# A change to a kernel

A Trainium2 kernel in raw Bass. Each change is traced through the code before it is run; then its result is given, and at the end why.

## The inputs

The reference program's inputs, by name, type and shape:

~~~text
x: float32 [2048, 512]
adj: float32 [2048, 2048]
L0_gnn_W_seq: float32 [512, 512]
L0_gnn_a1: float32 [32]
L0_gnn_a2: float32 [32]
L0_gnn_W_out: float32 [512, 512]
L0_gnn_b_out: float32 [512]
L0_ffn_gate: float32 [8, 512]
L0_ffn_corr_bias: float32 [8]
L0_ffn_w1: float32 [8, 256, 256]
L0_ffn_w2: float32 [8, 256, 256]
L0_ffn_fc1_w: float32 [256, 512]
L0_ffn_fc2_w: float32 [512, 256]
L0_ffn_up_w: float32 [2048, 512]
L0_ffn_down_w: float32 [512, 2048]
~~~

## The kernel

This version passes the check below. Parts that the changes do not touch are left out, as marked.

~~~python
from contextlib import ExitStack
import concourse.bass as bass
from concourse import mybir
f32 = mybir.dt.float32
f16 = mybir.dt.float16
f8 = mybir.dt.float8e4
f32r = mybir.dt.float32r
u8 = mybir.dt.uint8
u32 = mybir.dt.uint32
ALU = mybir.AluOpType
ACT = mybir.ActivationFunctionType
AX = mybir.AxisListType
P = 128
N = 2048
D = 512
H = 16
DH = D // H
T = N // P
KD = D // P
W1 = DH + 1
WD = 2 * W1
WV = 2 * WD
IC = 1024
IT = IC // P
NIC = N // IC
MB = 4
POOL_T = 12
AB = 3
UNITS = H * NIC
DVE_J = 7
E, LAT, INTER, SH = 8, 256, 256, 2048
TC = 512
NC_ = N // TC
TT = TC // P
KL, KI, FS = LAT // P, INTER // P, SH // P
EPS = 1e-5
ALPHA = 0.2
STEEP = 2.0 ** 60
ONE8, NEG8 = 56, 184
VTOP = 2.0 ** 14
def build(nc, x, adjT, w_seq, a1, a2, w_out, b_out, gateT, corr, w1T, w2T, fc1T, fc2T, upT, downT,
          ident_in, lower_in, out):
    s1_dram = nc.dram_tensor("s1_rows", (H, N), f32, kind="Internal").ap()
    x1_dram = nc.dram_tensor("x1_rows", (N, D), f32, kind="Internal").ap()
    w_dram = nc.dram_tensor("expert_weight_rows", (E, N), f32, kind="Internal").ap()
    ctx = ExitStack()
    with ctx:
        def sem(name):
            return ctx.enter_context(nc.semaphore(name))
        bank = [ctx.enter_context(nc.psum_tensor(f"bank{i}", [P, 512], f32)) for i in range(8)]
        SB0 = -(-nc.sbuf_base // 32) * 32
        def place(name, off, shape, dt=f32):
            return nc.alloc_sbuf_tensor_at(name, [P] + shape, dt, offset=SB0 + 4 * off)[:]
        WORDS = (nc.sbuf_usable_end - SB0) // 4
        O_ARENA = T * H * W1
        hid_t = place("hid", 0, [O_ARENA])
        arena = place("arena", O_ARENA, [WORDS - O_ARENA])
        def at(off, words, dt=f32):
            v = arena[:, off - O_ARENA:off - O_ARENA + words]
            return v if dt == f32 else v.bitcast(dt)
        O_ADJ, O_V, O_M, O_VS, O_VT, O_S1B, O_SUM = O_ARENA, 16640, 24832, 41216, 43328, 44384, 46432
        O_SMALL = O_SUM + 4 * IT * WD
        adj8 = at(O_ADJ, 8192, f8).rearrange("p (j i) -> p j i", j=T)
        adjw = at(O_ADJ, 8192, u32).rearrange("p (j i) -> p j i", j=T)
        x_sb = at(O_M, 8192).rearrange("p (t d) -> p t d", t=T)
        xnT = at(O_M + 8192, 8192).rearrange("p (k n) -> p k n", k=KD)
        m8 = at(O_M, 16384, f8).rearrange("p (b j i) -> p b j i", b=MB, j=T)
        mu8 = at(O_M, 16384, u8).rearrange("p (b j i) -> p b j i", b=MB, j=T)
        mw = at(O_M, 16384, u32).rearrange("p (b j i) -> p b j i", b=MB, j=T)
        adj_in = hid_t[:, 0:AB * N].rearrange("p (b i) -> p b i", b=AB)
        wseq_sb = hid_t[:, AB * N:AB * N + KD * D].rearrange("p (k n) -> p k n", k=KD)
        hid = hid_t.rearrange("p (t h c) -> p t h c", t=T, h=H)
        v_sb = at(O_V, T * D).rearrange("p (t d) -> p t d", t=T)
        vs = at(O_VS, 2112, f16).rearrange("p (b j c) -> p b j c", b=2, j=T)
        count = at(O_VS, N)
        wa_tmp = at(O_VS, 2 * KD * D).rearrange("p (s k h d) -> p s k h d", s=2, k=KD, h=H)
        vtmp = at(O_VT, 1056).rearrange("p (j c) -> p j c", j=T)
        s1b = at(O_S1B, 2048).rearrange("p (b i) -> p b i", b=NIC)
        sums = at(O_SUM, 2 * IT * WD).rearrange("p (b t c) -> p b t c", b=2, t=IT)
        scaled = at(O_SUM + 2 * IT * WD, 2 * IT * WD).rearrange("p (b t c) -> p b t c", b=2, t=IT)
        sT = at(O_SUM, N)[0:2 * H, :]
        top = [O_SMALL]
        def small(words, dt=f32):
            top[0] += words
            assert top[0] <= WORDS
            return at(top[0] - words, words, dt)
        ident = small(P)
        ones = small(P)
        ones16 = small(P // 2, f16)
        flag8 = small(N // 4, u8)
        flagw = flag8.bitcast(u32)
        s_nat = small(T * 2 * H).rearrange("p (t s) -> p t s", t=T)
        bval = small(T * H).rearrange("p (t h) -> p t h", t=T)
        nval = small(T * H).rearrange("p (t h) -> p t h", t=T)
        zval = small(T * H).rearrange("p (t h) -> p t h", t=T)
        zneg = small(T * H).rearrange("p (t h) -> p t h", t=T)
        neg_s2 = small(H * T).rearrange("p (h t) -> p h t", h=H)
        step_bias = small(H * T).rearrange("p (h t) -> p h t", h=H)
        bias_now = small(2 * T).rearrange("p (b t) -> p b t", b=2)
        coef = small(H * T * 2).rearrange("p (h t c) -> p h t c", h=H, t=T)
        wa = small(KD * 2 * H).rearrange("p (k s) -> p k s", k=KD)
        a_sb = small(2 * DH).rearrange("p (s d) -> p s d", s=2)
        stat6 = small(T * 6).rearrange("p (t c) -> p t c", t=T)
        mv = small(T * 2).rearrange("p (t c) -> p t c", t=T)
        std = small(T)
        rstd = small(T)
        vmx = small(T)
        tops = small(H + 1)
        topr = small(H + 1)
        gfac = small(2)
        x_loaded = [sem(f"x_loaded{g}") for g in range(4)]
        adj_loaded = [sem(f"adj_loaded{g}") for g in range(AB)]
        consts_loaded, wseq_loaded = sem("consts_loaded"), sem("wseq_loaded")
        dve_step, act_step = sem("dve_step"), sem("act_step")
        wa_ready, var_ready, std_ready, xn_ready = sem("wa_ready"), sem("var_ready"), sem("std_ready"), sem("xn_ready")
        xt_in_psum, xt_copied, seq_in_psum, v_copied = sem("xt_in_psum"), sem("xt_copied"), sem("seq_in_psum"), sem("v_copied")
        s_in_psum = sem("s_in_psum")
        s_copied, st_in_psum, st_copied, s1_stored = sem("s_copied"), sem("st_in_psum"), sem("st_copied"), sem("s1_stored")
# ... lines 119 to 123 left out
        SEQ_BANK = [bank[2], bank[3], bank[5], bank[6]]
        DEG_BANK = [bank[0], bank[1], bank[7], bank[4]]
        def setup_loads(sp):
            for g in range(4):
                sp.dma_start(x_sb[:, 4 * g:4 * g + 4, :],
                             x[512 * g:512 * g + 512, :].rearrange("(t p) d -> p t d", p=P)
                             ).then_inc(x_loaded[g], 16)
            for g in range(4):
                sp.wait_ge(x_loaded[g], 16)
            for n in range(T):
                if n >= AB:
                    sp.wait_ge(adj_cast, n - AB + 1)
                sp.dma_start(adj_in[:, n % AB, :], adjT[n * P:(n + 1) * P, :]).then_inc(adj_loaded[n % AB], 16)
        def setup_act(act):
            act.dma_start(ident, ident_in[:, :]).then_inc(consts_loaded, 16)
            act.dma_start(a_sb[:, 0, :], a1[None, :].to_broadcast([P, DH])).then_inc(consts_loaded, 16)
            act.dma_start(a_sb[:, 1, :], a2[None, :].to_broadcast([P, DH])).then_inc(consts_loaded, 16)
            act.dma_start(wseq_sb, w_seq.rearrange("(k p) n -> p k n", p=P)).then_inc(wseq_loaded, 16)
            def copy_xt(g):
                for t in range(4 * g, 4 * g + 4):
                    act.wait_ge(xt_in_psum, t + 1)
                    nc.scalar.copy(xnT[:, :, t * P:(t + 1) * P],
                                   bank[t % 2][:, :].rearrange("p (k n) -> p k n", k=KD)).then_inc(xt_copied, 1)
            def copy_v(*tiles):
                for t in tiles:
                    act.wait_ge(seq_in_psum, t + 1)
                    nc.scalar.copy(v_sb[:, t, :], SEQ_BANK[t % 4][:, :]).then_inc(v_copied, 1)
            def root(g):
                act.wait_ge(var_ready, g + 1)
                nc.scalar.activation(std[:, 4 * g:4 * g + 4], std[:, 4 * g:4 * g + 4], ACT.Sqrt).then_inc(std_ready, 1)
            root(0)
            for g in range(4):
                copy_xt(g)
                if g == 0:
                    root(1)
                copy_v(g)
                if g < 2:
                    root(g + 2)
            for c in range(4):
                act.wait_ge(st_in_psum, c + 1)
                nc.scalar.copy(sT[:, c * 512:(c + 1) * 512], bank[4 + 3 * (c % 2)][0:2 * H, :]).then_inc(st_copied, 1)
            act.wait_ge(st_copied, 4)
            act.dma_start(s1_dram[:, :], sT[0:H, :]).then_inc(s1_stored, 16)
            act.wait_ge(expin_ready, 1)
            nc.scalar.activation(coef.rearrange("p h t c -> p t h c")[:, :, :, 0], zval, ACT.Exp)
            nc.scalar.activation(coef.rearrange("p h t c -> p t h c")[:, :, :, 1], zneg, ACT.Exp)
            nc.scalar.activation(bval, nval, ACT.Exp).then_inc(act_step, 1)
            act.wait_ge(act_step, 1)
            nc.scalar.activation(nval, nval, ACT.Exp, scale=ALPHA).then_inc(exp_ready, 1)
            act.wait_ge(s1_stored, 16)
            for k in range(2):
                act.dma_start(s1b[:, k, :], s1_dram[0:1, k * IC:(k + 1) * IC].to_broadcast([P, IC])).then_inc(s1_staged[k], 16)
            return copy_v
        def setup_pool(pool):
            nc.gpsimd.memset(ones, 1.0)
            nc.gpsimd.memset(ones16, 1.0).then_inc(ones_ready, 1)
            def largest(n):
                cols = (slice(0, H), slice(H, H + 1))[n]
                pool.wait_ge(tops_ready, n + 1)
                nc.gpsimd.partition_all_reduce(topr[:, cols], tops[:, cols], P, bass.bass_isa.ReduceOp.max).then_inc(topr_ready, 1)
            pool.wait_ge(wseq_loaded, 16)
            pool.wait_ge(consts_loaded, 48)
            for k in range(2):
                last = nc.gpsimd.tensor_tensor(wa_tmp[:, k].rearrange("p k h d -> p (k h) d"),
                                               wseq_sb.rearrange("p k (h d) -> p (k h) d", d=DH),
                                               a_sb[:, k:k + 1, :].to_broadcast([P, KD * H, DH]), ALU.mult)
            last.then_inc(wa_step, 1)
            half = DH // 2
            steps = 1
            rows = wa_tmp.rearrange("p s k h d -> p (s k h) d")
            while half > 1:
                pool.wait_ge(wa_step, steps)
                nc.gpsimd.tensor_tensor(rows[:, :, 0:half], rows[:, :, 0:half], rows[:, :, half:2 * half],
                                        ALU.add).then_inc(wa_step, 1)
                steps += 1
                half //= 2
            pool.wait_ge(wa_step, steps)
            for k in range(2):
                last = nc.gpsimd.tensor_tensor(wa[:, :, k * H:(k + 1) * H], wa_tmp[:, k, :, :, 0], wa_tmp[:, k, :, :, 1], ALU.add)
            last.then_inc(wa_ready, 1)
            pool.wait_ge(wa_ready, 1)
            for t in range(1, POOL_T):
                pool.wait_ge(adj_cast, t + 1)
                if t > 1:
                    pool.wait_ge(counted, t - 1)
                nc.gpsimd.tensor_tensor(count, adj8[:, 0, :] if t == 1 else count, adj8[:, t, :], ALU.add).then_inc(counted, 1)
                if t == 5:
                    largest(0)
            largest(1)
        def setup_dve(dve):
            steps = [0]
            def step(ins):
                steps[0] += 1
                ins.then_inc(dve_step, 1)
                dve.wait_ge(dve_step, steps[0])
            def layer_norm(g):
                dve.wait_ge(x_loaded[g], 16)
                tiles = range(4 * g, 4 * g + 4)
                for t in tiles:
                    last = nc.vector.bn_stats(stat6[:, t, :], x_sb[:, t, :])
                step(last)
                for t in tiles:
                    last = nc.vector.bn_aggr(mv[:, t, :], stat6[:, t, :])
                step(last)
                nc.vector.tensor_scalar(std[:, 4 * g:4 * g + 4], mv[:, 4 * g:4 * g + 4, 1], EPS, None,
                                        ALU.add).then_inc(var_ready, 1)
                dve.wait_ge(std_ready, g + 1)
                step(nc.vector.reciprocal(rstd[:, 4 * g:4 * g + 4], std[:, 4 * g:4 * g + 4]))
                for t in tiles:
                    nc.vector.tensor_scalar(x_sb[:, t, :], x_sb[:, t, :], mv[:, t, 0:1], rstd[:, t:t + 1],
                                            ALU.subtract, ALU.mult).then_inc(xn_ready, 1)
            def cast_adjacency(*tiles):
                for t in tiles:
                    dve.wait_ge(adj_loaded[t % AB], 16 * (t // AB + 1))
                    nc.vector.tensor_scalar(adj8[:, t, :], adj_in[:, t % AB, :], -1.0, None, ALU.mult,
                                            saturate=False).then_inc(adj_cast, 1)
            def largest_v(*tiles):
                for t in tiles:
                    dve.wait_ge(v_copied, t + 1)
                    last = nc.vector.reduce_max(vmx[:, t:t + 1], v_sb[:, t, :], AX.X, apply_absolute_value=True)
                return last
            for g in range(4):
                layer_norm(g)
            cast_adjacency(0, 1, 2, 3, 4, 5)
            dve.wait_ge(s_in_psum, 1)
            nc.vector.tensor_copy(s_nat, bank[0][:, :].rearrange("p (t s) -> p t s", t=T)).then_inc(s_copied, 1)
            dve.wait_ge(s_copied, 1)
            nc.vector.reduce_max(tops[:, 0:H], s_nat[:, :, H:].rearrange("p t h -> p h t"), AX.X).then_inc(tops_ready, 1)
            nc.vector.tensor_scalar(neg_s2, s_nat[:, :, H:].rearrange("p t h -> p h t"), -1.0, None, ALU.mult)
            nc.vector.tensor_scalar(step_bias, s_nat[:, :, H:].rearrange("p t h -> p h t"), STEEP, None, ALU.mult)
            dve.wait_ge(topr_ready, 1)
            topb = topr[:, None, 0:H].to_broadcast([P, T, H])
            step(nc.vector.tensor_tensor(zval, s_nat[:, :, 0:H], topb, ALU.add))
            step(nc.vector.tensor_scalar(zneg, zval, -(1 - ALPHA), 0.0, ALU.mult, ALU.min))
            step(nc.vector.tensor_scalar(zval, zval, 1 - ALPHA, 0.0, ALU.mult, ALU.min))
            nc.vector.tensor_tensor(nval, s_nat[:, :, H:], topb, ALU.subtract).then_inc(expin_ready, 1)
            cast_adjacency(6, 7)
            largest_v(0, 1, 2, 3)
            def scale_columns():
                step(largest_v(14, 15))
                nc.vector.reduce_max(tops[:, H:H + 1], vmx, AX.X).then_inc(tops_ready, 1)
                dve.wait_ge(topr_ready, 2)
                step(nc.vector.tensor_scalar(gfac[:, 0:1], topr[:, H:H + 1], 1.0, 1 / VTOP, ALU.max, ALU.mult))
                step(nc.vector.reciprocal(gfac[:, 1:2], gfac[:, 0:1]))
                dve.wait_ge(exp_ready, 1)
                step(nc.vector.tensor_scalar(bval, bval, gfac[:, 1:2], None, ALU.mult))
                nc.vector.tensor_scalar(nval, nval, gfac[:, 1:2], -1.0, ALU.mult, ALU.mult).then_inc(bn_ready, 1)
            def apply_empty_rows(chunks):
                for c in chunks:
                    words = slice(c * P, (c + 1) * P)
                    dve.wait_ge(deg_in_psum, c + 1)
                    step(nc.vector.tensor_scalar(flag8[:, c * 512:(c + 1) * 512], DEG_BANK[c][:, :], 0.0, float(NEG8),
                                                 ALU.is_equal, ALU.mult))
                    step(nc.vector.tensor_tensor(adjw[:, :, words], adjw[:, :, words],
                                                 flagw[:, None, words].to_broadcast([P, T, P]), ALU.bitwise_or))
            return cast_adjacency, largest_v, scale_columns, apply_empty_rows
        def setup_pe(pe):
            def transpose(g):
                for t in range(4 * g, 4 * g + 4):
                    pe.wait_ge(xn_ready, t + 1)
                    if t >= 2:
                        pe.wait_ge(xt_copied, t - 1)
                    for k in range(KD):
                        last = nc.tensor.transpose(bank[t % 2][:, k * P:(k + 1) * P], x_sb[:, t, k * P:(k + 1) * P], ident)
                    last.then_inc(xt_in_psum, 1)
            def project(*tiles):
                for t in tiles:
                    pe.wait_ge(xt_copied, t + 1)
                    if t >= 4:
                        pe.wait_ge(v_copied, t - 3)
                    for k in range(KD):
                        last = nc.tensor.matmul(SEQ_BANK[t % 4][:, :], xnT[:, k, t * P:(t + 1) * P], wseq_sb[:, k, :],
                                                start=(k == 0), stop=(k == KD - 1))
                    last.then_inc(seq_in_psum, 1)
            def scores(c):
                pe.wait_ge(xt_copied, 4 * c + 4)
                if c >= 2:
                    pe.wait_ge(st_copied, c - 1)
                for k in range(KD):
                    last = nc.tensor.matmul(bank[4 + 3 * (c % 2)][0:2 * H, :], wa[:, k, :], xnT[:, k, c * 512:(c + 1) * 512],
                                            start=(k == 0), stop=(k == KD - 1))
                last.then_inc(st_in_psum, 1)
            def degrees(*chunks):
                for c in chunks:
                    nc.tensor.matmul(DEG_BANK[c][:, :], ones, count[:, c * 512:(c + 1) * 512], start=True, stop=False)
                    for t in range(POOL_T, T):
                        last = nc.tensor.matmul(DEG_BANK[c][:, :], ones16, adj8[:, t, c * 512:(c + 1) * 512],
                                                start=False, stop=(t == T - 1))
                    last.then_inc(deg_in_psum, 1)
# ... lines 313 to 358 left out
        def small_at(name, shape, dt=f32):
            words = 1
            for s in shape:
                words *= s
            top[0] += -(-words // 8) * 8
            assert top[0] <= WORDS
            return place(name, top[0] - -(-words // 8) * 8, shape, dt)
# ... lines 366 to 373 left out
        RT = 8
# ... lines 375 to 381 left out
        GT = 4
        WT_BANK = [bank[6], bank[6], bank[7], bank[6]]
        EARLY = 12
        LAGX, LAGG = 3, 5
        c2_loaded, wo_loaded, up_loaded, down_loaded = (sem(n) for n in ("c2_loaded", "wo_loaded", "up_loaded", "down_loaded"))
# ... lines 387 to 396 left out
        PAIRS = H // 2
        prod_ready, hi_copied, lo_ready, vtmp_free = sem("prod_ready"), sem("hi_copied"), sem("lo_ready"), sem("vtmp_free")
        dve_compared, act_compared, own_masked = sem("dve_compared"), sem("act_compared"), sem("own_masked")
        m_ready, unit_in_psum, sums_ready, sums_free = sem("m_ready"), sem("unit_in_psum"), sem("sums_ready"), sem("sums_free")
        act_passed, pe_passed = sem("act_passed"), sem("pe_passed")
        bias_copied, scaled_step = sem("bias_copied"), sem("scaled_step")
        GROUPS = [(0, 3), (3, 3), (6, 2)]
        GROUP_OF = [(g, i - GROUPS[g][0]) for i in range(IT) for g in [min(i // 3, 2)]]
        with nc.Block() as block:
            @block.sync
            def _(sp):
                setup_loads(sp)
                def stage_s1(p, k):
                    sp.dma_start(s1b[:, k % 2, :],
                                 s1_dram[bass.ds(2 * p + k // 2, 1), (k % 2) * IC:(k % 2 + 1) * IC].to_broadcast([P, IC])
                                 ).then_inc(s1_staged[k % 2], 16)
                def body(p, last):
                    for k in range(4):
                        if not (last and k >= 2):
                            sp.wait_ge(dve_compared, 4 * p + k + 1)
                            sp.wait_ge(act_compared, 4 * p + k + 1)
                            stage_s1(p + (k + 2) // 4, (k + 2) % 4)
                with sp.Fori(0, PAIRS - 1) as p:
                    body(p, False)
                body(PAIRS - 1, True)
                sp.wait_ge(unit_in_psum, UNITS - 3)
                sp.dma_start(wo_sb, w_out.rearrange("(k p) n -> p k n", p=P)).then_inc(wo_loaded, 16)
                sp.dma_start(ident2, ident_in[:, :]).then_inc(c2_loaded, 16)
                sp.dma_start(bout_sb[0:1, :], b_out[None, :]).then_inc(c2_loaded, 16)
                sp.dma_start(corr_sb, corr[None, :].to_broadcast([P, E])).then_inc(c2_loaded, 16)
                sp.dma_start(lower_sb.rearrange("p e f -> p (e f)"), lower_in[None, :].to_broadcast([P, E * E])).then_inc(c2_loaded, 16)
                sp.dma_start(gate_sb, gateT.rearrange("(k p) e -> p k e", p=P)).then_inc(c2_loaded, 16)
                for t in range(2):
                    sp.dma_start(xr[:, t, :], x[t * P:(t + 1) * P, :]).then_inc(xr_loaded[t], 16)
            @block.scalar
            def _(act):
                copy_v = setup_act(act)
                def compare(p, k):
                    b = k // 2
                    if k % 2 == 0:
                        nc.scalar.copy(bias_now[:, b, :], step_bias[:, 2 * p + b, :]).then_inc(bias_copied, 1)
                        act.wait_ge(bias_copied, 2 * p + b + 1)
                    act.wait_ge(s1_staged[k % 2], 32 * p + 16 * (k // 2 + 1))
                    act.sem_inc(act_passed, 1)
                    for j in range(DVE_J, T):
                        last = nc.scalar.activation(m8[:, k, j, :], s1b[:, k % 2, :], ACT.Sigmoid,
                                                    bias=bias_now[:, b, j:j + 1], scale=STEEP, saturate=False)
                    last.then_inc(act_compared, 1)
                def split_high(p, b):
                    act.wait_ge(prod_ready, 2 * p + b + 1)
                    nc.scalar.copy(vs[:, b, :, 0:WD], vtmp).then_inc(hi_copied, 1)
                def body(p, last):
                    for k in range(4):
                        act.wait_ge(unit_in_psum, 4 * p + k + 1)
                        if not last:
                            if k % 2:
                                split_high(p + 1, k // 2)
                            compare(p + 1, k)
# ... lines 455 to 467 left out
                act.wait_ge(c2_loaded, 80)
                act.wait_ge(lo_ready, H)
                act.wait_ge(unit_in_psum, UNITS - 2)
                nc.scalar.copy(wo_parts[:, 0, :, :], wo_sb)
                nc.scalar.copy(bout_parts[0:1, 0, :], bout_sb[0:1, :]).then_inc(wo_high, 1)
            @block.vector
            def _(dve):
                cast_adjacency, largest_v, scale_columns, apply_empty_rows = setup_dve(dve)
                def compare(p, k):
                    dve.wait_ge(s1_staged[k % 2], 32 * p + 16 * (k // 2 + 1))
                    for j in range(DVE_J):
                        last = nc.vector.tensor_scalar(mu8[:, k, j, :], s1b[:, k % 2, :],
                                                       neg_s2[:, 2 * p + k // 2, j:j + 1], float(ONE8), ALU.is_gt, ALU.mult)
                    last.then_inc(dve_compared, 1)
                def mask_own(p, k):
                    cols = slice((k % 2) * IC // 4, (k % 2 + 1) * IC // 4)
                    dve.wait_ge(dve_compared, 4 * p + k + 1)
                    nc.vector.tensor_tensor(mw[:, k, 0:DVE_J, :], mw[:, k, 0:DVE_J, :], adjw[:, 0:DVE_J, cols],
                                            ALU.bitwise_and).then_inc(own_masked, 1)
                def mask_acts(p, k):
                    cols = slice((k % 2) * IC // 4, (k % 2 + 1) * IC // 4)
                    dve.wait_ge(act_compared, 4 * p + k + 1)
                    dve.wait_ge(own_masked, 4 * p + k + 1)
                    nc.vector.tensor_tensor(mw[:, k, DVE_J:, :], mw[:, k, DVE_J:, :], adjw[:, DVE_J:, cols],
                                            ALU.bitwise_and).then_inc(m_ready, 1)
                def collect(p, k):
                    dve.wait_ge(sums_free, 4 * p + k + 1)
                    for g, (t0, n) in enumerate(GROUPS):
                        last = nc.vector.reduce_sum(
                            sums[:, k % 2, t0:t0 + n, :],
                            bank[3 * (k % 2) + g][:, 0:n * WV].rearrange("p (t s c) -> p t c s", t=n, s=2), AX.X)
                    last.then_inc(sums_ready, 1)
                def split_low():
                    dve.wait_ge(wo_high, 1)
                    nc.vector.tensor_tensor(wo_parts[:, 1, :, :], wo_sb, wo_parts[:, 0, :, :].bitcast(f32), ALU.subtract)
                    nc.vector.tensor_tensor(bout_parts[0:1, 1, :], bout_sb[0:1, :], bout_parts[0:1, 0, :].bitcast(f32),
                                            ALU.subtract)
                    nc.vector.tensor_scalar(ones_r[0:1, :], ident2[0:1, :], 0.0, 1.0, ALU.mult, ALU.add).then_inc(wo_low, 1)
                def body(p, last):
                    for k in range(4):
                        if last and k == 3:
                            split_low()
                        dve.wait_ge(unit_in_psum, 4 * p + k + 1)
                        collect(p, k)
                        if not last:
                            compare(p + 1, k)
                            mask_own(p + 1, k)
                        if k == 0:
                            mask_acts(p, 3)
                        elif not last:
                            mask_acts(p + 1, k - 1)
# ... lines 519 to 540 left out
                mask_acts(0, 1)
                compare(0, 2)
                mask_own(0, 2)
                compare(0, 3)
                mask_own(0, 3)
                mask_acts(0, 2)
                with dve.Fori(0, PAIRS - 1) as p:
                    body(p, False)
                body(PAIRS - 1, True)
            @block.gpsimd
            def _(pool):
                setup_pool(pool)
                def build(p, b):
                    h = 2 * p + b
                    pool.wait_ge(vtmp_free, 2 * p + b + 1)
                    vh = v_sb.rearrange("p t (h d) -> p t h d", h=H)[:, :, h, :]
                    for c, val in enumerate((bval, nval)):
                        nc.gpsimd.tensor_tensor(vtmp[:, :, c * W1:c * W1 + DH], vh,
                                                val[:, :, bass.ds(h, 1)].to_broadcast([P, T, DH]), ALU.mult)
                        last = nc.gpsimd.tensor_copy(vtmp[:, :, c * W1 + DH:(c + 1) * W1], val[:, :, bass.ds(h, 1)])
                    last.then_inc(prod_ready, 1)
                    pool.wait_ge(prod_ready, 2 * p + b + 1)
                    pool.wait_ge(hi_copied, 2 * p + b + 1)
                    nc.gpsimd.tensor_tensor(vs[:, b, :, WD:], vtmp, vs[:, b, :, 0:WD], ALU.subtract).then_inc(lo_ready, 1)
                    pool.wait_ge(lo_ready, 2 * p + b + 1)
                    pool.sem_inc(vtmp_free, 1)
                def combine(p, k):
                    h = 2 * p + k // 2
                    tiles = slice((k % 2) * IT, (k % 2 + 1) * IT)
                    pool.wait_ge(sums_ready, 4 * p + k + 3)
                    for c in range(2):
                        last = nc.gpsimd.tensor_tensor(
                            scaled[:, k % 2, :, c * W1:(c + 1) * W1], sums[:, k % 2, :, c * W1:(c + 1) * W1],
                            coef[:, h, tiles, c:c + 1].to_broadcast([P, IT, W1]), ALU.mult)
                    last.then_inc(scaled_step, 1)
                    pool.wait_ge(scaled_step, 4 * p + k + 1)
                    nc.gpsimd.tensor_tensor(hid[:, tiles, h, :], scaled[:, k % 2, :, 0:W1],
                                            scaled[:, k % 2, :, W1:], ALU.add).then_inc(sums_free, 1)
                def body(p, last):
                    for k in range(4):
                        if k % 2 and not last:
                            pool.wait_ge(unit_in_psum, 4 * p + k + 1)
                            build(p + 1, k // 2)
                        combine(p, k)
# ... lines 585 to 590 left out
                with pool.Fori(0, PAIRS - 1) as p:
                    body(p, False)
                body(PAIRS - 1, True)
            @block.tensor
            def _(pe):
                setup_pe(pe)
                with pe.Fori(0, PAIRS) as p:
                    for k in range(4):
                        b = k // 2
                        if k % 2 == 0:
                            pe.wait_ge(lo_ready, 2 * p + b + 1)
                        pe.wait_ge(sums_ready, 4 * p + k + 1)
                        pe.wait_ge(m_ready, 4 * p + k + 1)
                        pe.sem_inc(pe_passed, 1)
                        for i in range(IT):
                            g, slot = GROUP_OF[i]
                            o = bank[3 * (k % 2) + g][:, slot * WV:(slot + 1) * WV]
                            od = o.rearrange("p (s c) -> p s c", s=2)[:, :, W1:WD]
                            for j in range(T):
                                last = nc.tensor.matmul(o, m8[:, k, j, i * P:(i + 1) * P], vs[:, b, j, :],
                                                        start=(j == 0), stop=(j == T - 1))
                                for ja in range(T if j == 0 else 0):
                                    nc.tensor.matmul(
                                        od, adj8[:, ja, (k % 2) * IC + i * P:(k % 2) * IC + (i + 1) * P],
                                        vs[:, b, ja, :].rearrange("p (s c) -> p s c", s=2)[:, :, W1:WD],
                                        start=False, stop=False, skip_group_check=True)
                        last.then_inc(unit_in_psum, 1)
        def project_sync(sp):
            def store(t):
                sp.wait_ge(x1_ready, t + 1)
                sp.dma_start(x1_dram[t * P:(t + 1) * P, :], x1[:, t, :]).then_inc(
                    x1_stored if t < EARLY else x1_stored_late, 16)
# ... lines 623 to 635 left out
        def project_act(act, prepare, unit):
# ... lines 637 to 639 left out
            def copy_h(t):
                act.wait_ge(ht_in_psum, t + 1)
                if t >= 2:
                    act.wait_ge(y_in_psum, t - 1)
                nc.scalar.copy(hT[:, t % 2, 0, :, :],
                               bank[t % 2][:, :].rearrange("p (k n) -> p k n", k=KD)).then_inc(ht_copied, 1)
            def elu_parts(t):
                act.wait_ge(y_in_psum, t + 1)
                if t >= 2:
                    act.wait_ge(x1_ready, t - 1)
                nc.scalar.activation(neg[:, t % 2, :], bank[2 + t % 2][:, :], ACT.Relu, scale=-1.0).then_inc(neg_step, 1)
                nc.scalar.activation(pos[:, t % 2, :], bank[2 + t % 2][:, :], ACT.Relu).then_inc(pos_ready, 1)
                act.wait_ge(neg_step, t + 1)
                nc.scalar.activation(neg[:, t % 2, :], neg[:, t % 2, :], ACT.Exp, scale=-1.0).then_inc(e_ready, 1)
            def high_of_xt(t):
                act.wait_ge(xt2_in_psum, t + 1)
                nc.scalar.copy(xhl[0][:, :, t * P:(t + 1) * P],
                               bank[4 + t % 2][:, :].rearrange("p (k n) -> p k n", k=KD)).then_inc(xth_copied, 1)
            def exp_gate(g):
                act.wait_ge(gate_in_psum, RT * (g + 1))
                nc.scalar.activation(enx[:, RT * g:RT * g + RT, :],
                                     bank[6 + g][:, 0:RT * E].rearrange("p (t e) -> p t e", t=RT),
                                     ACT.Exp, scale=-1.0).then_inc(enx_ready, 1)
            def copy_w(g):
                act.wait_ge(wt_in_psum, g + 1)
                if g >= 2:
                    act.wait_ge(w_stored, 16 * (g - 1))
                nc.scalar.copy(wT[:, g % 2, :], WT_BANK[g][0:E, :]).then_inc(wt_copied, 1)
            copy_h(0)
            for t in range(T):
# ... lines 670 to 689 left out
        def project_pool(pool):
            nc.gpsimd.memset(minus_half, -0.5).then_inc(half_ready, 1)
            pool.wait_ge(half_ready, 1)
            def normalise(t):
                pool.wait_ge(rden_ready, 1 if t < 2 else 2)
                if t >= 2:
                    pool.wait_ge(ht_in_psum, t - 1)
                nc.gpsimd.tensor_tensor(hn[:, t % 2, :].rearrange("p (h d) -> p h d", h=H), hid[:, t, :, 0:DH],
                                        rden[:, t, :].rearrange("p (h o) -> p h o", o=1).to_broadcast([P, H, DH]),
                                        ALU.mult).then_inc(hn_ready, 1)
            def root(t):
                pool.wait_ge(var2_ready, t + 1)
                nc.gpsimd.tensor_tensor(rstd2[:, t:t + 1], std2[:, t:t + 1], minus_half, ALU.pow).then_inc(std2_ready, 1)
            for t in range(T + 3):
                if t < T:
# ... lines 705 to 707 left out
        def project_dve(dve, prepare, unit):
            steps = [0]
            def step(ins):
                steps[0] += 1
                ins.then_inc(d2, 1)
                dve.wait_ge(d2, steps[0])
            def low_of_h(t):
                dve.wait_ge(ht_copied, t + 1)
                nc.vector.tensor_tensor(hT[:, t % 2, 1, :, :], bank[t % 2][:, :].rearrange("p (k n) -> p k n", k=KD),
                                        hT[:, t % 2, 0, :, :].bitcast(f32), ALU.subtract).then_inc(ht_low, 1)
            nc.vector.reciprocal(rden[:, 0:2, :], hid[:, 0:2, :, DH]).then_inc(rden_ready, 1)
            nc.vector.reciprocal(rden[:, 2:, :], hid[:, 2:, :, DH]).then_inc(rden_ready, 1)
            dve.wait_ge(c2_loaded, 80)
            step(nc.vector.tensor_copy(gate_hl[:, 0, :, :], gate_sb))
            nc.vector.tensor_tensor(gate_hl[:, 1, :, :], gate_sb, gate_hl[:, 0, :, :].bitcast(f32),
                                    ALU.subtract).then_inc(gate_ready, 1)
            def residual(t):
                dve.wait_ge(xr_loaded[t % 2], 16 * (t // 2 + 1))
                dve.wait_ge(pos_ready, t + 1)
                dve.wait_ge(hn_ready, t + 1)
                step(nc.vector.scalar_tensor_tensor(out=x1[:, t, :], in0=xr[:, t % 2, :], scalar=-1.0,
                                                    in1=pos[:, t % 2, :], op0=ALU.add, op1=ALU.add))
                dve.wait_ge(e_ready, t + 1)
                nc.vector.tensor_tensor(x1[:, t, :], x1[:, t, :], neg[:, t % 2, :], ALU.add).then_inc(x1_ready, 1)
                dve.wait_ge(x1_ready, t + 1)
                step(nc.vector.bn_stats(stat62[:, t % 2, :], x1[:, t, :]))
                step(nc.vector.bn_aggr(mv2[:, t, :], stat62[:, t % 2, :]))
            def norm(t):
                dve.wait_ge(std2_ready, t + 1)
                if t >= 2:
                    dve.wait_ge(xt2_in_psum, t - 1)
                nc.vector.tensor_scalar(xn2[:, t % 2, :], x1[:, t, :], mv2[:, t, 0:1], rstd2[:, t:t + 1],
                                        ALU.subtract, ALU.mult).then_inc(xn2_ready, 1)
            def low_of_xt(t):
                dve.wait_ge(xth_copied, t + 1)
                cols = slice(t * P, (t + 1) * P)
                nc.vector.tensor_tensor(xhl[1][:, :, cols], bank[4 + t % 2][:, :].rearrange("p (k n) -> p k n", k=KD),
                                        xhl[0][:, :, cols].bitcast(f32), ALU.subtract).then_inc(xtl_ready, 1)
# ... lines 746 to 762 left out
            def route_choice(g):
                tt = nc.vector.tensor_tensor
                mine = sfc.rearrange("p t (e o) -> p t e o", o=1).to_broadcast([P, RT, E, E])
                other = sfc.rearrange("p t (o f) -> p t o f", o=1).to_broadcast([P, RT, E, E])
                tt(larger, other, mine, ALU.is_gt)
                step(tt(pairs, other, mine, ALU.is_equal))
                step(tt(pairs, pairs, lower_sb[:, None, :, :].to_broadcast([P, RT, E, E]), ALU.mult))
                step(tt(pairs, pairs, larger, ALU.add))
                step(nc.vector.reduce_sum(chosen, pairs, AX.X))
            def route_weights(g):
                tt = nc.vector.tensor_tensor
                step(nc.vector.tensor_scalar(chosen, chosen, 1.5, None, ALU.is_lt))
                step(tt(chosen, chosen, score, ALU.mult))
                step(nc.vector.reduce_sum(wsum[:, 0, :], chosen, AX.X))
                step(nc.vector.tensor_scalar(wsum[:, 0, :], wsum[:, 0, :], 1e-20, None, ALU.add))
                step(nc.vector.reciprocal(wsum[:, 1, :], wsum[:, 0, :]))
                tt(w_all[:, RT * g:RT * g + RT, :], chosen,
                   wsum[:, 1, :].rearrange("p (t o) -> p t o", o=1).to_broadcast([P, RT, E]), ALU.mult).then_inc(w_ready, 1)
                dve.wait_ge(w_ready, g + 1)
            def spread(t):
                nc.vector.tensor_scalar(std2[:, t:t + 1], mv2[:, t, 1:2], EPS, None, ALU.add).then_inc(var2_ready, 1)
# ... lines 784 to 816 left out
            def transpose_h(t):
                pe.wait_ge(hn_ready, t + 1)
                if t >= 2:
                    pe.wait_ge(ht_low, t - 1)
                for k in range(KD):
                    last = nc.tensor.transpose(bank[t % 2][:, k * P:(k + 1) * P], hn[:, t % 2, k * P:(k + 1) * P], ident2)
                last.then_inc(ht_in_psum, 1)
            def project(t):
                pe.wait_ge(ht_low, t + 1)
                if t >= 2:
                    pe.wait_ge(pos_ready, t - 1)
                for a in range(2):
                    nc.tensor.matmul(bank[2 + t % 2][:, :], ones_r[0:1, :], bout_parts[0:1, a, :], start=(a == 0), stop=False)
                terms = [(k, a, b) for k in range(KD) for a, b in ((0, 0), (0, 1), (1, 0))]
                for n, (k, a, b) in enumerate(terms):
                    last = nc.tensor.matmul(bank[2 + t % 2][:, :], hT[:, t % 2, a, k, :], wo_parts[:, b, k, :],
                                            start=False, stop=(n == len(terms) - 1))
                last.then_inc(y_in_psum, 1)
            def transpose_x(t):
                pe.wait_ge(xn2_ready, t + 1)
                if t >= 2:
                    pe.wait_ge(xtl_ready, t - 1)
                for k in range(KD):
                    last = nc.tensor.transpose(bank[4 + t % 2][:, k * P:(k + 1) * P], xn2[:, t % 2, k * P:(k + 1) * P], ident2)
                last.then_inc(xt2_in_psum, 1)
            def gate(t):
                pe.wait_ge(xtl_ready, t + 1)
                terms = [(k, a, b) for k in range(KD) for a, b in ((0, 0), (0, 1), (1, 0))]
                for n, (k, a, b) in enumerate(terms):
                    last = nc.tensor.matmul(bank[6 + t // RT][:, t % RT * E:(t % RT + 1) * E], xhl[a][:, k, t * P:(t + 1) * P],
                                            gate_hl[:, b, k, :], start=(n == 0), stop=(n == len(terms) - 1))
                last.then_inc(gate_in_psum, 1)
            def transpose_w(g):
                pe.wait_ge(w_ready, g // 2 + 1)
                for q in range(GT):
                    last = nc.tensor.transpose(WT_BANK[g][0:E, q * P:(q + 1) * P], w_all[:, GT * g + q, :], ident2)
                last.then_inc(wt_in_psum, 1)
# ... lines 854 to 884 left out
        GEN = KL + FS + E * KI
        EXP0 = KL + FS
        NS = GEN - KL
        EB = 4
# ... lines 889 to 902 left out
        def up_bank(n):
            if n < KL:
                return bank[n]
            if n < EXP0:
                return bank[n % 4]
            return (bank[0], bank[1], bank[4], bank[5])[(n - EXP0) % 4]
# ... lines 909 to 918 left out
        def a_source(n):
            if n < KL:
                return fc1_sb[:, :, n * P:(n + 1) * P]
            if n < EXP0:
                return up_sb[:, :, (n - KL) * P:(n - KL + 1) * P]
            e, q = divmod(n - EXP0, KI)
            return ew[:, e % EB, 0, :].rearrange("p (k i) -> p k i", k=KL)[:, :, q * P:(q + 1) * P]
        def b_source(n):
            if n < EXP0:
                return down_sb[:, n - KL, :]
            e, q = divmod(n - EXP0, KI)
            return ew[:, e % EB, 1, q * LAT:(q + 1) * LAT]
        def expert_loaded(eng, c, n):
            if n >= EXP0 and (n - EXP0) % KI == 0:
                e = (n - EXP0) // KI
                eng.wait_ge(ew_loaded[e % EB], 32 * (E // EB) * c + 32 * (e // EB + 1))
        with nc.Block() as block:
            @block.sync
            def _(sp):
                project_sync(sp)
                sp.dma_start(fc2_sb, fc2T.rearrange("(k p) n -> p k n", p=P)).then_inc(fc2_loaded, 16)
                with sp.Fori(0, NC_) as c:
                    for t in range(TT):
                        sp.wait_ge(stored[t], 16 * c + 16)
                        sp.sem_inc(sp_passed, 1)
                        sp.dma_start(acc[:, t, :], x1_dram[bass.ds(c * TC + t * P, P), :]).then_inc(x1_loaded[t], 16)
                    for e in range(E):
                        sp.wait_ge(expert_used, E * c + e + 1)
# ... lines 947 to 955 left out
                    for t in range(TT):
                        sp.wait_ge(acc_done, 2 * TT * c + 3 * TT + t + 1)
                        sp.sem_inc(sp_passed, 1)
                        sp.dma_start(out[bass.ds(c * TC + t * P, P), :], acc[:, t, :]).then_inc(stored[t], 16)
                for t in range(TT):
                    sp.wait_ge(stored[t], 16 * (NC_ + 1))
            @block.scalar
            def _(act):
                def high_a(c, n):
                    expert_loaded(act, c, n)
                    src = a_source(n)
                    nc.scalar.copy(sa[:, n % 2, 0, 0:src.shape[1], :], src).then_inc(a_high, 1)
                def prepare():
                    act.wait_ge(up_loaded, 16)
                    act.wait_ge(fc1_loaded, 16)
                    act.wait_ge(x1_stored, 16 * EARLY)
                    act.wait_ge(xn2_ready, EARLY)
                    high_a(0, 0)
                    high_a(0, 1)
                def high_h(c, n):
                    act.wait_ge(sq_ready, NS * c + n - KL + 1)
                    act.wait_ge(down_done, NS * c + n - KL + 1)
                    nc.scalar.copy(hhl[:, n % 2, 0, :], relu_sb[:, n % 2, :]).then_inc(h_high, 1)
                def unit(c, n, last=False):
                    act.wait_ge(up_in_psum, GEN * c + n + 1)
                    if n < KL:
                        nc.scalar.copy(lhl[:, 0, n, :], up_bank(n)[:, :]).then_inc(relu_ready, 1)
                    else:
                        act.wait_ge(h_ready, NS * c + n - KL + 1)
# ... lines 985 to 991 left out
                    if n >= KL:
                        m = n - KL
                        act.wait_ge(down_done, NS * c + m + 1)
                        src = b_source(n)
                        nc.scalar.copy(sb_[:, n % 2, 0, 0:src.shape[1]], src).then_inc(b_high, 1)
                def body(c, last):
                    for n in range(KL, GEN):
                        unit(c, n, last)
                    high_h(c, GEN - 1)
                    act.wait_ge(down_done, NS * c + NS + 2)
                    for l in range(KL):
                        nc.scalar.copy(comb_sb[:, l, :], cb[l][:, :]).then_inc(comb_ready, 1)
                    if not last:
                        for n in range(KL):
                            unit(c + 1, n)
# ... lines 1007 to 1015 left out
            def _(dve):
# ... lines 1017 to 1019 left out
                def low_a(n, count):
                    if n >= EXP0:
                        return
                    dve.wait_ge(a_high, count)
                    src = a_source(n)
                    kk = src.shape[1]
                    nc.vector.tensor_tensor(sa[:, n % 2, 1, 0:kk, :], src, sa[:, n % 2, 0, 0:kk, :].bitcast(f32),
                                            ALU.subtract).then_inc(a_ready, 1)
                def prepare():
                    low_a(0, 1)
                    low_a(1, 2)
                def low_h(c, n):
                    m = n - KL
                    dve.wait_ge(h_high, NS * c + m + 1)
                    nc.vector.tensor_tensor(hhl[:, n % 2, 1, :], relu_sb[:, n % 2, :], hhl[:, n % 2, 0, :].bitcast(f32),
                                            ALU.subtract).then_inc(h_ready, 1)
                    if n >= EXP0 and (n - EXP0) % KI == KI - 1:
                        dve.wait_ge(h_ready, NS * c + m + 3)
                        dve.wait_ge(eb_ready, E * KI * c + n - EXP0 + 1)
                        dve.sem_inc(expert_used, 1)
                def unit(c, n, last=False):
# ... lines 1041 to 1046 left out
                    elif n < EXP0:
                        nc.vector.tensor_tensor(r, r, r, ALU.mult).then_inc(sq_ready, 1)
                        if n > KL:
                            low_h(c, n - 1)
                    else:
# ... lines 1052 to 1054 left out
                        dve.wait_ge(sq_ready, NS * c + m)
                        nc.vector.tensor_tensor(rw, r, wrow[:, e % 2, :], ALU.mult).then_inc(w_scaled, 1)
                        low_h(c, n - 1)
                        dve.wait_ge(w_scaled, E * KI * c + n - EXP0 + 1)
                        nc.vector.tensor_tensor(r, r, rw, ALU.mult).then_inc(sq_ready, 1)
                    if n + 2 < GEN:
                        low_a(n + 2, GEN * c + n + 3)
# ... lines 1062 to 1074 left out
                def body(c, last):
                    for n in range(KL, GEN):
                        unit(c, n, last)
                    low_h(c, GEN - 1)
                    if not last:
                        for n in range(KL):
                            unit(c + 1, n)
                    for t in range(TT):
                        dve.wait_ge(y2_in_psum, TT * c + t + 1)
                        dve.wait_ge(acc_done, 2 * TT * c + 2 * TT + t + 1)
                        nc.vector.tensor_tensor(acc[:, t, :], ob[t][:, :], acc[:, t, :], ALU.add).then_inc(acc_done, 1)
# ... lines 1086 to 1107 left out
            def _(pe):
                TERMS = ((0, 0), (0, 1), (1, 0))
# ... lines 1110 to 1159 left out
                def body(c, last):
                    for n in range(KL, GEN):
                        if n + 2 < GEN:
                            up(c, n + 2)
                        elif not last:
                            up(c + 1, n + 2 - GEN)
                        down(c, n)
                    pe.wait_ge(fc2_loaded, 16)
                    pe.wait_ge(comb_ready, KL * c + KL)
                    for t in range(TT):
                        for l in range(KL):
                            mm = nc.tensor.matmul(ob[t][:, :], comb_sb[:, l, t * P:(t + 1) * P], fc2_sb[:, l, :],
                                                  start=(l == 0), stop=(l == KL - 1))
                        mm.then_inc(y2_in_psum, 1)
                    if not last:
                        for n in range(KL):
                            up(c + 1, n + 2)
# ... lines 1177 to 1181 left out
_INS = ["x", "adjT", "w_seq", "a1", "a2", "w_out", "b_out", "gateT", "corr", "w1T", "w2T", "fc1T", "fc2T", "upT",
        "downT", "ident", "lower"]
def kernel(**inputs):
# ... lines 1185 to 1209 left out
    for name in _INS:
        a = np.ascontiguousarray(data[name])
        arrays[f"in_{name}"] = a
        args.append(nc.dram_tensor(f"in_{name}", a.shape, mybir.dt.from_np(a.dtype), kind="ExternalInput").ap())
    args.append(nc.dram_tensor("out_0", (N, D), f32, kind="ExternalOutput").ap())
# ... lines 1215 to 1218 left out
~~~

## The check

Each version is built for the chip and then run in the instruction-level simulator with its race detector on. The run must end, and the outputs must be finite and agree with the reference within bounds. A version can fail by a data race, a semaphore race, a deadlock, NaN or inf, wrong values, a read of memory that it has not written, or a refusal by the build. The simulator fills memory that was never written with NaN and refuses most reads of bytes that still belong to an earlier tile.

## Change 1, to the kernel above

~~~diff
--- before.py
+++ after.py
@@ -58,7 +58,7 @@
         def at(off, words, dt=f32):
             v = arena[:, off - O_ARENA:off - O_ARENA + words]
             return v if dt == f32 else v.bitcast(dt)
-        O_ADJ, O_V, O_M, O_VS, O_VT, O_S1B, O_SUM = O_ARENA, 16640, 24832, 41216, 43328, 44384, 46432
+        O_ADJ, O_V, O_M, O_VS, O_VT, O_S1B, O_SUM = O_ARENA, 16640, 25088, 41472, 43584, 44640, 46688
         O_SMALL = O_SUM + 4 * IT * WD
         adj8 = at(O_ADJ, 8192, f8).rearrange("p (j i) -> p j i", j=T)
         adjw = at(O_ADJ, 8192, u32).rearrange("p (j i) -> p j i", j=T)
@@ -70,7 +70,7 @@
         adj_in = hid_t[:, 0:AB * N].rearrange("p (b i) -> p b i", b=AB)
         wseq_sb = hid_t[:, AB * N:AB * N + KD * D].rearrange("p (k n) -> p k n", k=KD)
         hid = hid_t.rearrange("p (t h c) -> p t h c", t=T, h=H)
-        v_sb = at(O_V, T * D).rearrange("p (t d) -> p t d", t=T)
+        v_sb = at(O_V, T * H * W1).rearrange("p (t h c) -> p t h c", t=T, h=H)
         vs = at(O_VS, 2112, f16).rearrange("p (b j c) -> p b j c", b=2, j=T)
         count = at(O_VS, N)
         wa_tmp = at(O_VS, 2 * KD * D).rearrange("p (s k h d) -> p s k h d", s=2, k=KD, h=H)
@@ -90,8 +90,8 @@
         flag8 = small(N // 4, u8)
         flagw = flag8.bitcast(u32)
         s_nat = small(T * 2 * H).rearrange("p (t s) -> p t s", t=T)
-        bval = small(T * H).rearrange("p (t h) -> p t h", t=T)
-        nval = small(T * H).rearrange("p (t h) -> p t h", t=T)
+        bn = small(T * H * 2).rearrange("p (t h c) -> p t h c", t=T, h=H)
+        bval, nval = bn[:, :, :, 0], bn[:, :, :, 1]
         zval = small(T * H).rearrange("p (t h) -> p t h", t=T)
         zneg = small(T * H).rearrange("p (t h) -> p t h", t=T)
         neg_s2 = small(H * T).rearrange("p (h t) -> p h t", h=H)
@@ -147,7 +147,7 @@
             def copy_v(*tiles):
                 for t in tiles:
                     act.wait_ge(seq_in_psum, t + 1)
-                    nc.scalar.copy(v_sb[:, t, :], SEQ_BANK[t % 4][:, :]).then_inc(v_copied, 1)
+                    nc.scalar.copy(v_sb[:, t, :, 0:DH], SEQ_BANK[t % 4][:, :].rearrange("p (h d) -> p h d", h=H)).then_inc(v_copied, 1)
             def root(g):
                 act.wait_ge(var_ready, g + 1)
                 nc.scalar.activation(std[:, 4 * g:4 * g + 4], std[:, 4 * g:4 * g + 4], ACT.Sqrt).then_inc(std_ready, 1)
@@ -176,6 +176,7 @@
             return copy_v
         def setup_pool(pool):
             nc.gpsimd.memset(ones, 1.0)
+            nc.gpsimd.memset(v_sb[:, :, :, DH], 1.0)
             nc.gpsimd.memset(ones16, 1.0).then_inc(ones_ready, 1)
             def largest(n):
                 cols = (slice(0, H), slice(H, H + 1))[n]
@@ -240,7 +241,7 @@
             def largest_v(*tiles):
                 for t in tiles:
                     dve.wait_ge(v_copied, t + 1)
-                    last = nc.vector.reduce_max(vmx[:, t:t + 1], v_sb[:, t, :], AX.X, apply_absolute_value=True)
+                    last = nc.vector.reduce_max(vmx[:, t:t + 1], v_sb[:, t, :, 0:DH], AX.XY, apply_absolute_value=True)
                 return last
             for g in range(4):
                 layer_norm(g)
@@ -420,6 +421,7 @@
                     body(p, False)
                 body(PAIRS - 1, True)
                 sp.wait_ge(unit_in_psum, UNITS - 3)
+                sp.wait_ge(lo_ready, H)
                 sp.dma_start(wo_sb, w_out.rearrange("(k p) n -> p k n", p=P)).then_inc(wo_loaded, 16)
                 sp.dma_start(ident2, ident_in[:, :]).then_inc(c2_loaded, 16)
                 sp.dma_start(bout_sb[0:1, :], b_out[None, :]).then_inc(c2_loaded, 16)
@@ -553,11 +555,10 @@
                 def build(p, b):
                     h = 2 * p + b
                     pool.wait_ge(vtmp_free, 2 * p + b + 1)
-                    vh = v_sb.rearrange("p t (h d) -> p t h d", h=H)[:, :, h, :]
-                    for c, val in enumerate((bval, nval)):
-                        nc.gpsimd.tensor_tensor(vtmp[:, :, c * W1:c * W1 + DH], vh,
-                                                val[:, :, bass.ds(h, 1)].to_broadcast([P, T, DH]), ALU.mult)
-                        last = nc.gpsimd.tensor_copy(vtmp[:, :, c * W1 + DH:(c + 1) * W1], val[:, :, bass.ds(h, 1)])
+                    last = nc.gpsimd.tensor_tensor(
+                        vtmp.rearrange("p t (c d) -> p t c d", c=2),
+                        v_sb[:, :, bass.ds(h, 1), :].to_broadcast([P, T, 2, W1]),
+                        bn[:, :, bass.ds(h, 1), :].rearrange("p t o c -> p t c o").to_broadcast([P, T, 2, W1]), ALU.mult)
                     last.then_inc(prod_ready, 1)
                     pool.wait_ge(prod_ready, 2 * p + b + 1)
                     pool.wait_ge(hi_copied, 2 * p + b + 1)
~~~

### Trace

1. The diff, in order:
 - Offsets: O_V stays at 16640; O_M, O_VS, O_VT, O_S1B and O_SUM each rise by 256 words.
 - `v_sb` becomes [P,16,16,33]; column 32 of each head is new.
 - `bval` and `nval` become the interleaved halves of one tile `bn`.
 - `copy_v` writes columns 0:DH of each head.
 - Pool gains a memset of `v_sb[:, :, :, DH]`.
 - `largest_v` reduces over AX.XY.
 - SP gains `sp.wait_ge(lo_ready, H)` before the `wo_sb` load.
 - `build` replaces four Pool instructions with one tensor_tensor.

2. Offsets. `v_sb` needs 16*16*33 = 8448 words, so it ends at 16640 + 8448 = 25088, the new O_M. The m8 buffers take 16384 and end at 41472, the new O_VS. `vs` takes 2112 and ends at 43584 = O_VT. `vtmp` takes 1056 and ends at 44640 = O_S1B. `s1b` takes 2048 and ends at 46688 = O_SUM. O_SMALL is 46688 + 4*8*66 = 48800. No two of these overlap. `x_sb` and `xnT` lie inside 25088..41472. `wa_tmp` covers 41472..45568 and `sT` 46688..48736, with the same relative overlaps as before the shift.

3. Space. The small tiles sum to 128+128+64+512+512 = 1344; six tiles of 256 (`bn` counting as two) give 2880; with 32, 512, 128, 64, 96 and 32 the sum is 3744; the last small ones add 84, giving 3828. The top is 52628 words, or 210512 bytes. The Trainium skill puts usable space near 208 KiB, 212992 bytes per partition, leaving 2480 bytes less the alignment of `SB0`. The printed `small` tiles fit for a modest base. `small_at` also advances `top[0]`, but whether `top` is reset before those calls is in left-out lines.

4. The memset. It writes 256 words at a step of 33, on Pool, into SBUF: a legal operand. Does anything else own 16640..25088 early? `adj8` ends at 16640, and `adj_in` and `wseq_sb` lie in `hid_t`. `x_sb` starts at 25088. Nothing printed overlaps. ACT's `v_sb[:, t, :, 0:DH]` writes words 33h..33h+31, while the memset writes 33h+32, so no byte is shared.

5. Is the memset complete before Pool reads column 32 in `build`? The memset carries no increment. It stands before the `ones16` memset and many Pool instructions whose increments Pool itself waits for: `pool.wait_ge(wa_step, steps)`, then `pool.wait_ge(wa_ready, 1)`. Each Q7 core owns its 16 partitions and runs its share of the instructions in turn. The skill's GpSimd rule names a read of partitions that a different core wrote, and here both instructions stay within each partition; but the Bass page also says that same-engine waits are often required. The waits on later Pool completions stand between, and they order the two. The suspicion falls.

6. `copy_v`. Output [P,16,32] with steps 33 and 1; input a 512-word bank viewed as [P,16,32]. Both sides have 512 elements. The `v_copied` increments are unchanged, 16 in all. PE's `pe.wait_ge(v_copied, t - 3)` keeps its meaning.

7. `largest_v`. With a 2-D free view, AX.X alone would give 16 results; AX.XY covers h and d and gives one per partition, matching `vmx[:, t:t+1]`. The 1.0 column is excluded by 0:DH, so the maximum is unchanged.

8. `bn` writers. DVE writes `nval` (steps 32 and 2) and increments `expin_ready`. ACT waits for it, reads `nval` with Exp into `bval`, increments `act_step`, waits, then rewrites `nval` and increments `exp_ready`. DVE waits for `exp_ready`, scales `bval` inside `step`, then `nval` with `bn_ready`. The `bval` scaling is complete by the wait in `step` before `bn_ready` can rise. Interleaving adds no unordered pair, even if whole ranges rather than words are compared. Pool's wait on `bn_ready` would be in left-out lines; the old `build` needed the same two values at the same point.

9. `build`, shapes. Output `vtmp` viewed [P,16,2,33]: steps 66, 33, 1. Input 0: `v_sb[:, :, ds(h,1), :]` is [P,16,1,33], broadcast over c: steps 528, 0, 1. Input 1: [P,16,1,2] reordered to [P,16,2,1], broadcast over d: steps 32, 1, 0. Three free dims in each; the skill names the tensor_tensor layout as three 3-D patterns, and `route_choice` uses [P,RT,E,E] with two broadcasts. Both inputs and the output are SBUF fp32, so Pool may hold them.

10. `build`, values, for h = 0, 7 and 15. The offset in `v_sb` is 33h: 0, 231, 495, ending at 527 within the 528-word tile row. The offset in `bn` is 2h: 0, 14, 30, ending at 31 within 32. For c=0, d<32 the result is v*bval; at d=32 it is 1.0*bval, exactly bval. For c=1 the same holds with nval. These are the bytes the four removed instructions wrote, in the order `coef[..., c]` expects. `prod_ready` still rises once per head on the only writer, so ACT's `split_high` and Pool's own `prod_ready` wait keep their counts. The removed block held no wait.

11. The new SP wait. `lo_ready` gets one increment per head, 16 in all, and H = 16, so it is met. The last build, (7,1), waits for `unit_in_psum` 28 in body p=6, k=3. It also needs `hi_copied` 16 from ACT's `split_high`, which waits on `prod_ready` and on unit 28. Nothing there needs the SP loads, which stand after every `stage_s1`, so no cycle forms.

12. Why is that wait needed? Without it, `unit_in_psum` 29 allows the loads while build(7,1) may still read `v_sb`. If `wo_sb` or its neighbours keep literal offsets at 24832, words 24832..25088 now belong to the tail of `v_sb`. `lo_ready` 16 comes from the last Pool subtract, after Pool's own wait on `prod_ready` 16, so the `v_sb` reads have ended. ACT's writes of `wo_parts` already follow `act.wait_ge(lo_ready, H)`.

13. Other second-phase places are in left-out lines. With literal offsets, a buffer once in slot k of m8 now lies in slot k or the tail of slot k-1, freed no later. A buffer at the old O_VS would touch the tail of m8 slot 3, freed last; with symbolic offsets it moves along. The printed lines do not decide this and show no such buffer.

14. Weighing. No printed line yields a fault. Doubt remains over unseen second-phase placement and remaining space. The riskiest new access is the `wo_sb` load beside the longer `v_sb`, closed by `sp.wait_ge(lo_ready, H)`; next is the ones column, closed by the `wa_step` waits. The forecast is a pass.

Verdict before the run: it passes the check (chance of passing: 77 in 100).

### Result

The version passed the check. It also gave the right result on a Trainium2 chip.

## Why change 1 passed

A near version failed with a data race:

~~~text
RaceCondition: Single-core race (core 0)
WRITE(wo_sb_55) without proper synchronization with prior op READ(arena_50) which is Pool instruction #145, but this WRITE is only synchronized with Pool instructions through #138. The current op is SDMA packets on HWDGE queue of SP (qSPDynamicHW) engines 0,1,2,3,4,5,6,7,8,9,10,11,12,13,14,15 (#50 on engine 0).
Prior Instruction I-1123 :  PL TensorTensor out=[dt.float32@arena_50_set+35136:[[44766, 128], [1, 1056]]] in=[dt.float32@arena_50_set:R[Pool_tmp_1130][[44766, 128], [528, 16], [0, 2], [1, 33]], dt.float32@arena_50_set:R[Pool_tmp_1138][[44766, 128], [32, 16], [1, 2], [0, 33]]] op=AluOpType.mult  update:S[prod_ready]++1
[cut]
~~~

From that version to this one:

~~~diff
--- before.py
+++ after.py
@@ -422,4 +422,5 @@
                 body(PAIRS - 1, True)
                 sp.wait_ge(unit_in_psum, UNITS - 3)
+                sp.wait_ge(lo_ready, H)
                 sp.dma_start(wo_sb, w_out.rearrange("(k p) n -> p k n", p=P)).then_inc(wo_loaded, 16)
                 sp.dma_start(ident2, ident_in[:, :]).then_inc(c2_loaded, 16)
~~~

The weak place is the last head's product. `v_sb` is now 8448 words and runs from 16640 to 25088; it used to stop at 24832. In `build(7,1)` Pool reads column block 495 to 527 of each 528-word row, and in tile 15 that is words 25055 to 25087, above the old end.

SP's `sp.wait_ge(unit_in_psum, UNITS - 3)` asks for 29. Unit 29 uses head 14, so PE needs only `lo_ready` 15 for it. `build(7,1)` starts once unit 28 is done, so its product may still be running at 29.

The near version lacks only `sp.wait_ge(lo_ready, H)`. Its message names the SP write of `wo_sb` against the Pool TensorTensor #145, which updates `prod_ready`; Pool was ordered only through #138. The printed input strides 528, 0, 1 and 32, 1, 0 are those of the new `build`. The input that overlaps is likely the `v_sb` tail, since the address of `wo_sb` is not printed.

The added wait closes it: `lo_ready` reaches 16 only from the last subtract, which Pool issues after `pool.wait_ge(prod_ready, 2 * p + b + 1)` at 16. The rule comes from the message and the code: a load into reused SBUF, in the same block as another engine's last compute read of it and with no barrier between, needs a wait that covers that read. Before the change, likely the old `v_sb` end kept the load clear of these reads.

The trace in hindsight. The forecast was right. Step 12 decided it: it found that 29 does not cover `build(7,1)` and that `lo_ready` 16 does, and the near version's message shows that fault. Steps 12 and 13 rested on unprinted second-phase addresses, step 3 on the left-out use of `top`, step 8 on an unseen Pool wait for `bn_ready`, and step 11's total of 16 on left-out first builds. The pass settles the space, build and ordering doubts for this version in the checker; the separate chip run gave the right result.

To carry over. When a buffer grows into space that a later phase reuses, find its last reader and check that the wait before each reusing load covers that reader, not just the consumer counted before.
